# A change to a kernel

A Trainium2 kernel in raw Bass. Each change is traced through the code before it is run; then its result is given, and at the end why.

## The inputs

From the reference program:

~~~python
kernel_name = 'mk_macaron_d1_jaxref_r4_aebc8a'
_drawn_inputs = setup_inputs
def setup_inputs(seed: int=0):
    np.random.seed(seed)
    _w = jnp.asarray
    def _L0_attn_setup():
        import jax, jax.numpy as jnp
        import numpy as np
        NUM_HEADS = 16
        LN_EPS = 1e-05
        FEAT_EPS = 0.0001
        key = jax.random.key(seed)
        ks = jax.random.split(key, 4)
        B, L, D = (2, 512, 256)
        scale = 0.02
        return {'x': jax.random.normal(ks[0], (B, L, D), dtype=jnp.float32), 'Wqkv': jax.random.normal(ks[1], (3 * D, D), dtype=jnp.float32) * scale, 'bqkv': jnp.zeros((3 * D,), dtype=jnp.float32), 'Wout': jax.random.normal(ks[2], (D, D), dtype=jnp.float32) * scale, 'bout': jnp.zeros((D,), dtype=jnp.float32), 'gamma': jnp.ones((D,), dtype=jnp.float32), 'beta': jnp.zeros((D,), dtype=jnp.float32)}
    _L0_attn_in = _L0_attn_setup()
    def _L0_ffn_setup():
        import jax, jax.numpy as jnp
        import numpy as np
        BLOCK = 16
        _GRID = jnp.array([0.0, 0.5, 1.0, 1.5, 2.0, 3.0, 4.0, 6.0], dtype=jnp.float32)
        _MID = jnp.array([0.25, 0.75, 1.25, 1.75, 2.5, 3.5, 5.0], dtype=jnp.float32)
        def fp4_quant_dequant(x):
            shape = x.shape
            xb = x.reshape(shape[:-1] + (shape[-1] // BLOCK, BLOCK))
            scale = jnp.max(jnp.abs(xb), axis=-1, keepdims=True) / 6.0
            scale = jnp.maximum(scale, jnp.float32(1e-12))
            xn = xb / scale
            idx = jnp.searchsorted(_MID, jnp.abs(xn))
            q = _GRID[idx] * jnp.sign(xn) * scale
            return q.reshape(shape)
        def fp4_linear(x, w):
            xq = fp4_quant_dequant(x)
            wq = fp4_quant_dequant(w)
            return jnp.einsum('bsk,nk->bsn', xq, wq)
        key = jax.random.key(seed)
        k1, k2, k3, k4 = jax.random.split(key, 4)
        H, I = (256, 704)
        x = jax.random.normal(k1, (4, 1024, H), dtype=jnp.float32)
        w_gate = jax.random.normal(k2, (I, H), dtype=jnp.float32) * 0.02
        w_up = jax.random.normal(k3, (I, H), dtype=jnp.float32) * 0.02
        w_down = jax.random.normal(k4, (H, I), dtype=jnp.float32) * 0.02
        return {'x': x, 'w_gate': w_gate, 'w_up': w_up, 'w_down': w_down}
    _L0_ffn_in = _L0_ffn_setup()
    _d = {'L0_attn_x': _L0_attn_in['x'], 'L0_attn_Wqkv': _L0_attn_in['Wqkv'], 'L0_attn_bqkv': _L0_attn_in['bqkv'], 'L0_attn_Wout': _L0_attn_in['Wout'], 'L0_attn_bout': _L0_attn_in['bout'], 'L0_attn_gamma': _L0_attn_in['gamma'], 'L0_attn_beta': _L0_attn_in['beta'], 'L0_ffn_w_gate': _L0_ffn_in['w_gate'], 'L0_ffn_w_up': _L0_ffn_in['w_up'], 'L0_ffn_w_down': _L0_ffn_in['w_down']}
    _x0 = _d['L0_attn_x']
    _d['L0_attn_x'] = jax.random.normal(jax.random.fold_in(jax.random.key(seed), 1), (16, 1024, 256), dtype=_x0.dtype)
    del _x0
    return _d
def setup_inputs(seed=0):
    import zlib
    import numpy as np
    out = dict(_drawn_inputs(seed))
    spreads = {'L0_attn_bqkv': (0.0, 0.1),
     'L0_attn_bout': (0.0, 0.1),
     'L0_attn_gamma': (1.0, 0.2),
     'L0_attn_beta': (0.0, 0.1)}
    factors = {'L0_ffn_w_gate': 3.281, 'L0_ffn_w_up': 3.259, 'L0_ffn_w_down': 3.286}
    for name, (base, spread) in spreads.items():
        noise = np.random.default_rng([zlib.crc32(name.encode()), seed]).standard_normal(out[name].shape)
        drawn = base * np.exp(spread * noise) if base else spread * noise
        out[name] = jnp.asarray(drawn.astype(out[name].dtype))
    for name, factor in factors.items():
        out[name] = (out[name] * factor).astype(out[name].dtype)
    return out
~~~

## The kernel

This version passes the check below. Parts that the changes do not touch are left out, as marked.

~~~python
from contextlib import ExitStack
from dataclasses import dataclass
from typing import Callable
import math
import concourse.bass as bass
from concourse import mybir
F32 = mybir.dt.float32
F16 = mybir.dt.float16
BF16 = mybir.dt.bfloat16
I16 = mybir.dt.int16
I32 = mybir.dt.int32
ALU = mybir.AluOpType
ACT = mybir.ActivationFunctionType
AXX = mybir.AxisListType.X
RMAX = bass.bass_isa.ReduceOp.max
P = 128
D = 256
DC = D // P
INNER = 704
SUB = P // 2
BLK = 16
XB = D // BLK
HB = INNER // BLK
HEADS, E = 16, 16
# ... lines 25 to 36 left out
def blocks(ap):
    return ap.rearrange("p (b k) -> p b k", k=BLK)
def over_block(ap, n):
    return ap.unsqueeze(2).to_broadcast([ap.shape[0], n, BLK])
def column(ap, t):
    return ap[:, bass.ds(t, 1)]
def valid(t, n):
# ... lines 44 to 56 stand in the diff
    def loop_end(n_ahead, begin, turn):
        return begin + (N - n_ahead - begin) // turn * turn
# ... lines 59 to 72 stand in the diff
def macaron(nc, x, wqkv, bqkv, wout, bout, gamma, beta, wg, wu, wd, out):
    B, L, _ = x.shape
    N = B * L // P
    CH = L // P
    x_t = x.rearrange("b (c p) d -> (b c) p d", p=P)
    out_t = out.rearrange("b (c p) d -> (b c) p d", p=P)
    with ExitStack() as whole:
# ... lines 80 to 88 left out
        unscale = sbuf("unscale", [P, 4])
# ... lines 90 to 95 left out
        A = attention_constants(sbuf, N)
        area = (nc.sbuf_base + 31) // 32 * 32
        sbuf("stage_area", [P, (nc.sbuf_usable_end - nc.sbuf_base) // 4 - 16])
        def at(name, offset, shape, dt=F32):
            return nc.alloc_sbuf_tensor_at(name, shape, dt, offset=area + offset)
# ... lines 101 to 112 left out
        def _(sp):
# ... lines 114 to 122 left out
            in_order(sp, ffn_step, -5, -4)
            of_attn.load_v(sp, 4, 8)
            in_order(sp, ffn_step, -4, -3)
            of_attn.load_rows(sp)
            in_order(sp, ffn_step, -3, 1)
            in_order(sp, ffn_step, 1, 2)
            of_ffn.turn_hi(sp)
            of_ffn.turn_lo(sp)
# ... lines 131 to 137 stand in the diff
            sp.wait_ge(stored, 16 * N)
        @block.vector
        def _(dve):
            ffn_step = of_ffn_0.vector
# ... lines 142 to 144 left out
            in_order(dve, ffn_step, -6, -3)
# ... lines 146 to 159 left out
            of_attn.powers(dve)
            of_ffn.values(dve, 2)
            in_order(dve, ffn_step, 0, 1)
            of_ffn.lower(dve, 2)
# ... lines 164 to 170 stand in the diff
            ffn_step = of_ffn_0.gpsimd
            of_ffn.gpsimd(pool)
            of_attn.gpsimd(pool)
            in_order(pool, ffn_step, -6, -4)
            of_ffn.quotients(pool, 0)
            of_ffn.quotients(pool, 1)
            in_order(pool, ffn_step, -4, -1)
# ... lines 178 to 265 left out
def prepare_ffn(nc, sem, scratch, wg, wu, wd, wgu_hi, wgu_lo, wd_hi, wd_lo, unscale, ident, ident16, minus_half, eps, minus_one, offsets):
    COLS = DC * INNER
    NB = COLS // BLK
# ... lines 269 to 271 left out
    with ExitStack() as scope:
        names = ("gate", "up", "down")
        taken = 0
        def sb(shape, dt=F32):
            nonlocal taken
            cols = math.prod(shape[1:]) * (1 if dt == F32 else 0.5)
            first, taken = taken, taken + -(-int(cols) // 8) * 8
# ... lines 279 to 281 left out
        scale, inv = [[sb([P, NB]) for _ in names] for _ in range(2)]
        quarter = [sb([P, COLS], I16) for _ in names]
# ... lines 284 to 293 left out
        ps = scope.enter_context(nc.psum_tensor("ps_prep", [P, 5, 1024], F16))
# ... lines 295 to 297 left out
        step, top_ready, top_turned = sem("prep_step"), sem("prep_top"), sem("prep_top_turned")
# ... lines 299 to 354 left out
        def powers(dve, first, end):
            at = slice(first, end)
# ... lines 357 to 386 left out
        for n, dst in ((0, wgu_hi), (1, wgu_lo)):
            for w in GATE_UP:
                for a, b in ((0, RT // 2 + 1), (RT // 2 + 1, RT)):
                    src = [(hi, lo)[n][w][:, t * P:(t + 1) * P] for t in range(a, b)]
                    at = slice(w * INNER + a * SUB, w * INNER + b * SUB)
# ... lines 392 to 400 left out
        def tensor_gate_up(pe):
            for s, (w, n, src, _) in enumerate(sets):
# ... lines 403 to 410 left out
                for j, a in enumerate(src):
                    last = nc.tensor.transpose(ps[:, s % 3, j * P:(j + 1) * P], a, ident16[:])
                last.then_inc(set_turned, 1)
            drained(pe)
        def turn_hi(sp):
            sp.wait_ge(hi_ready, DOWN + 1)
            for t in range(DC):
                at = slice(t * P, (t + 1) * P)
# ... lines 419 to 452 left out
X_AHEAD = 4
W = INNER + D
def ffn_places(**first):
    places, at = {}, 45696
# ... lines 457 to 467 left out
def ffn(nc, S, T, at, N, half, x_sb, x_t, out_t, wgu_hi, wgu_lo, wd_hi, wd_lo, unscale, minus_half, eps, minus_one, offsets,
        x_loaded, attn_added, stored):
    base, round_base = half * N, half * (N + X_AHEAD)
    with ExitStack() as scope:
# ... lines 472 to 474 left out
        def pair(name, shape, dt=F32):
            return [at(f"ffn{half}_{name}{j}", place[name][j], shape, dt) for j in range(2)]
# ... lines 477 to 483 left out
        scale = pair("scale", [P, W // BLK])
        y = sb("y", [P, W])
        quarter = sb("quarter", [P, W], I16)
# ... lines 487 to 506 left out
        def ready(eng, name, t, k=1, per=1):
            eng.wait_ge(S[name], (t + base) * per + k)
        def freed(eng, name, t, bufs, per=1):
            before = t + base - bufs + 1
            if not (isinstance(before, int) and before <= 0):
                eng.wait_ge(S[name], before * per)
# ... lines 513 to 519 left out
        def round_freed(eng, name, r, bufs):
            before = r + X_AHEAD + round_base - bufs + 1
            if not (isinstance(before, int) and before <= 0):
                eng.wait_ge(S[name], before)
        def in_round(r):
            if not valid(r, N) and not valid(r + X_AHEAD, N):
                return None
            return slice(0 if valid(r, N) else INNER, W if valid(r + X_AHEAD, N) else INNER)
        def blocks_in(cols):
            return slice(cols.start // BLK, cols.stop // BLK)
        def load(sp, t):
            if not (isinstance(t, int) and t == 0):
# ... lines 532 to 538 stand in the diff
                load(sp, tl)
            if valid(tx, N):
                ready(sp, "x_split", tx)
                sp.sem_inc(S["turn"], 1)
                freed(sp, "up_done", tx, 2)
                sp.sem_inc(S["turn"], 1)
                sp.dma_start_transpose(xT[par][:], x_hl[par][:]).then_inc(S["xT" + even_odd], 16)
            if valid(th, N):
                ready(sp, "h_split", th)
                sp.sem_inc(S["turn"], 1)
                freed(sp, "down_done", th, 2)
                sp.sem_inc(S["turn"], 1)
                sp.dma_start_transpose(hT[par][:], h_hl[par][:]).then_inc(S["hT" + even_odd], 16)
            if half == 1 and valid(to, N):
# ... lines 553 to 559 stand in the diff
            if valid(th, N):
                ready(dve, "up_done", th)
                ready(dve, "silu", th)
                nc.vector.scalar_tensor_tensor(hx[par][:, 0:INNER], ps_gu[par][:, INNER:2 * INNER], unscale[:, 1:2], silu[:], ALU.mult, ALU.mult).then_inc(S["h"], 1)
            if front:
# ... lines 565 to 568 left out
                nc.vector.tensor_reduce(amax[:, blocks_in(front)], blocks(hx[par][:, front]), AXX, ALU.max, apply_absolute_value=True).then_inc(S["amax"], 1)
            if front:
# ... lines 571 to 573 left out
                at = blocks_in(front)
                nc.vector.tensor_scalar(scale[par][:, at], amax[:, at], 1.0 / (6.0 * HALF_MIN), MIN_SCALE / HALF_MIN, ALU.mult, ALU.max).then_inc(S["scale"], 1)
# ... lines 576 to 587 left out
            if back:
# ... lines 589 to 593 left out
                nc.vector.tensor_scalar(q[oth][:, back].bitcast(I16), odd[:, back].bitcast(I16), TO_CODE, TO_CODE, ALU.add, ALU.subtract).then_inc(S["q"], 1)
            if front:
                round_ready(dve, "inv", i)
                round_freed(dve, "quarter", i, 1)
                nc.vector.tensor_tensor(blocks(y[:, front]), blocks(hx[par][:, front]), over_block(inv[:, at], at.stop - at.start), ALU.mult).then_inc(S["y"], 1)
            if valid(tx, N):
                ready(dve, "x_scale_hi", tx)
                nc.vector.tensor_tensor(x_scale_lo[par][:], scale[par][:, HB:], x_scale_hi[par][:], ALU.subtract).then_inc(S["x_scale_lo"], 1)
            if valid(th - 1, N):
                ready(dve, "h_scale_hi", th - 1)
                nc.vector.scalar_tensor_tensor(h_scale_lo[oth][:], scale[oth][:, 0:HB], h_rpow2[oth][:], h_scale_hi[oth][:], ALU.mult, ALU.subtract).then_inc(S["h_scale_lo"], 1)
            if valid(th, N):
                ready(dve, "h_top", th)
                freed(dve, "h_unscale", th, 2)
                nc.vector.tensor_scalar(h_pow2[par][:].bitcast(I32), h_top[:].bitcast(I32), EXP_MASK, None, ALU.bitwise_and).then_inc(S["h_pow2"], 1)
# ... lines 609 to 615 stand in the diff
                ready(pool, "var", ts)
                freed(pool, "xn", ts, 2)
                nc.gpsimd.tensor_tensor(rstd[oth][:], var[oth][:], eps[:], ALU.add).then_inc(S["var_eps"], 1)
                ready(pool, "var_eps", ts)
                nc.gpsimd.tensor_tensor(rstd[oth][:], rstd[oth][:], minus_half[:, 0:1], ALU.pow).then_inc(S["rstd"], 1)
            if valid(ts, N):
                ready(pool, "rstd", ts)
            if valid(tx, N):
                round_ready(pool, "q", i - 2)
                ready(pool, "x_scale_lo", tx)
                turned_before(pool, "xT", tx, par)
                nc.gpsimd.tensor_tensor(blocks(x_hl[par][:, 0:D]), blocks(q[par][:, INNER:]), over_block(x_scale_hi[par][:], XB), ALU.mult)
            if valid(ts, N):
                nc.gpsimd.tensor_scalar(shift[oth][:], neg_mean[oth][:], 16.0, rstd[oth][:], ALU.mult, ALU.mult).then_inc(S["shift"], 1)
            if valid(tx, N):
                nc.gpsimd.tensor_tensor(blocks(x_hl[par][:, D:]), blocks(q[par][:, INNER:]), over_block(x_scale_lo[par][:], XB), ALU.mult).then_inc(S["x_split"], 1)
            if valid(th, N):
                round_ready(pool, "q", i - 2)
                ready(pool, "h_scale_lo", th)
# ... lines 635 to 641 stand in the diff
            if valid(tg, N):
                ready(act, "gate_done", tg)
                freed(act, "h", tg, 1)
                nc.scalar.activation(silu[:], ps_gu[par][:, 0:INNER], ACT.Silu, scale=unscale[:, 0:1]).then_inc(S["silu"], 1)
            if back:
                round_ready(act, "y", i - 1)
                round_freed(act, "odd", i - 1, 1)
                nc.scalar.activation(quarter[:, back], y[:, back], ACT.Identity, bias=offsets[:, 0:1], scale=4.0 / HALF_MIN).then_inc(S["quarter"], 1)
            if valid(tm, N):
                if half == 1 and isinstance(tm, int) and tm == 0:
                    for even_odd in ("_even", "_odd"):
                        act.wait_ge(T["xT" + even_odd], N * 8)
                if half == 0:
                    act.wait_ge(x_loaded, (tm + 1) * 16)
                else:
                    act.wait_ge(attn_added, tm + 1)
                freed(act, "shift", tm, 2)
                nc.scalar.activation(scaled_x[:], x_sb[:, tm, :], ACT.Copy, scale=-1.0 / (16.0 * D), accum_out=neg_mean[par][:]).then_inc(S["neg_mean"], 1)
            if valid(tm, N):
                ready(act, "neg_mean", tm)
                freed(act, "var_eps", tm, 2)
            if valid(ts, N):
                ready(act, "h_rpow2", ts)
                freed(act, "h_split", ts, 2)
                nc.scalar.activation(h_scale_hi[oth][:], scale[oth][:, 0:HB], ACT.Copy, scale=h_rpow2[oth][:]).then_inc(S["h_scale_hi"], 1)
                nc.scalar.activation(column(h_unscale, ts), h_pow2[oth][:], ACT.Copy, scale=unscale[:, 2:3]).then_inc(S["h_unscale"], 1)
            if valid(tm, N):
                nc.scalar.activation(squares[par][:], x_sb[:, tm, :], ACT.Square, bias=neg_mean[par][:], scale=1.0 / 16.0, accum_out=var[par][:]).then_inc(S["var"], 1)
            if valid(tn, N):
                if half == 1 and isinstance(tn, int) and tn < 2:
                    act.wait_ge(T["v_done"], N)
                    act.wait_ge(T["k_odd"], N + tn - 1)
                ready(act, "shift", tn)
                round_freed(act, "y", i + 1, 2)
            if back:
                round_ready(act, "quarter", i - 1)
                round_freed(act, "q", i - 1, 1)
                if half == 1 and isinstance(i, int) and i == 1 - X_AHEAD:
                    act.wait_ge(T["num_done"], N)
# ... lines 681 to 687 stand in the diff
                    pe.wait_ge(T["kv_first"], N)
                    pe.wait_ge(T["o_ready"], N)
                turned(pe, "xT", tg, par)
                freed(pe, "silu", tg, 2)
                freed(pe, "h", tg, 2)
                terms = [(c, wgu_hi, c % DC) for c in range(2 * DC)] + [(c, wgu_lo, c) for c in range(DC)]
                for s, (a, b) in enumerate(GU_SLICES):
                    for n, (c, w, k) in enumerate(terms):
                        last = nc.tensor.matmul(ps_gu[par][:, a:b], xT[par][:, c, :], w[:, k, a:b], start=(n == 0), stop=(n == len(terms) - 1))
                    if s == 1:
                        last.then_inc(S["gate_done"], 1)
                last.then_inc(S["up_done"], 1)
            if valid(td, N):
                if half == 1 and isinstance(td, int) and td == 0:
                    pe.wait_ge(T["z_gamma"], N)
                turned(pe, "hT", td, par)
                freed(pe, "added", td, 1)
                terms = [(c, wd_hi) for c in range(HLC)] + [(c, wd_lo) for c in range(HIC)]
                for n, (c, w) in enumerate(terms):
                    last = nc.tensor.matmul(ps_down[:, 0:D], hT[par][:, c, :], w[:, c, :], start=(n == 0), stop=(n == len(terms) - 1))
# ... lines 708 to 714 stand in the diff
VW = E + 1
QT = 3 * DC
@dataclass
class Constants:
    w_hi: object
    w_lo: object
    unscale: object
# ... lines 722 to 736 left out
def attention_constants(sbuf, N):
    def sb(name, shape, dt=F32):
        return sbuf("attn_" + name, shape, dt)
    return Constants(sb("w_hi", [P, QT + DC, DC, P], F16), sb("w_lo", [P, QT + DC, DC, P], F16), sb("unscale", [P, 2]), sb("o_scale", [P, 3]), sb("one", [P, 1]),
                     sb("rows", [P, 3, D]), sb("causal", [P, SUB]), sb("diag", [P, DC, 2 * PAIRS]), sb("even", [P, 1]), sb("odd", [P, 1]),
# ... lines 742 to 748 stand in the diff
def attention(nc, S, at, N, x_sb, A, ident, minus_half, eps, F, attn_added, set_up):
    unscale, o_scale, one, rows, causal, diag, even, odd, of_pair, of_pair_eps, eps2, own, ones3, bout3, feat_eps, keep = (
        A.unscale, A.o_scale, A.one, A.rows, A.causal, A.diag, A.even, A.odd, A.of_pair, A.of_pair_eps, A.eps2, A.own, A.ones3, A.bout3, A.feat_eps, A.keep)
    with ExitStack() as scope:
        def sb(name, shape, dt=F32):
            return at("attn_" + name, ATTN_PLACES[name], shape, dt)
        def pair(name, shape, dt=F32):
            return [at(f"attn_{name}{j}", ATTN_PLACES[name][j], shape, dt) for j in range(2)]
# ... lines 757 to 760 left out
        rstd = pair("rstd", [P, 2])
        shift = pair("shift", [P, 1])
        xn = sb("xn", [P, D])
        x_hl = pair("x_hl", [P, 2 * D], F16)
        xT = pair("xT", [P, 2 * DC, P], F16)
        expo = pair("expo", [P, 2 * DC, P])
        q_feat = pair("q_feat", [P, DC, P])
# ... lines 768 to 775 stand in the diff
        before = pair("before", [P, DC, PAIRS, VW])
        den, rden = sb("den", [P, HEADS]), sb("rden", [P, HEADS])
        o = sb("o", [P, D])
        o_hl = pair("o_hl", [P, 2 * D], F16)
        oT = pair("oT", [P, 2 * DC, P], F16)
# ... lines 781 to 784 left out
        ps_sc = psum("ps_sc", [P, 2, DC, 2, 2, SUB])
# ... lines 786 to 788 left out
        def ready(eng, name, t, k=1, per=1):
            eng.wait_ge(S[name], t * per + k)
        def freed(eng, name, t, bufs, per=1):
            before = t - bufs + 1
            if not (isinstance(before, int) and before <= 0):
                eng.wait_ge(S[name], before * per)
        def last_turned(eng, name):
# ... lines 796 to 803 stand in the diff
        def half_state(s):
            return (ps_kT_first, ps_v_second)[s][:, D:D + WIDE]
        def by_head(ap):
# ... lines 807 to 830 stand in the diff
                freed(sp, "proj_done", to, 2)
                sp.sem_inc(S["turn"], 1)
                sp.dma_start_transpose(oT[oth][:], o_hl[oth][:]).then_inc(S["oT" + even_odd], 16)
            if valid(tx, N):
                ready(sp, "x_split", tx)
                sp.sem_inc(S["turn"], 1)
# ... lines 837 to 843 stand in the diff
                if isinstance(ts, int) and ts == 0:
                    dve.wait_ge(S["consts"], CONSTS)
                dve.wait_ge(F["added"], ts + 1)
# ... lines 847 to 849 left out
            if valid(tz, N):
                ready(dve, "proj_done", tz)
                freed(dve, "z_stats", tz, 1)
                if not (isinstance(tz, int) and tz < 2):
                    dve.wait_ge(S["rstd"], tz + 5)
# ... lines 855 to 861 stand in the diff
            if valid(ts, N):
                ready(dve, "sums", ts)
            if valid(ta, N):
# ... lines 865 to 868 left out
            if valid(tz, N):
                nc.vector.bn_aggr(mv[oth][:, 2:4], z_bn6[:]).then_inc(S["z_stats"], 1)
# ... lines 871 to 876 left out
                nc.vector.scalar_tensor_tensor(by_head(before[par][:]), by_head(mid[oth][:]), column(keep, i), by_head(second[:]), ALU.mult, ALU.add).then_inc(S["before"], 1)
# ... lines 878 to 882 left out
                nc.vector.tensor_scalar(den[:].rearrange("p (g h) -> p g h", g=2), num[:, :, :, E], 4.0 * FEAT_EPS, o_scale[:, 2:3], ALU.add, ALU.mult).then_inc(S["den"], 1)
# ... lines 884 to 886 left out
            if valid(tm, N):
                ready(dve, "den", tm)
                nc.vector.reciprocal(rden[:], den[:]).then_inc(S["rden"], 1)
            if valid(tm, N):
# ... lines 891 to 894 left out
                nc.vector.tensor_tensor(o[:].rearrange("p (g h e) -> p g h e", g=2, e=E), num[:, :, :, 0:E],
                                        rden[:].rearrange("p (g h) -> p g h", g=2).unsqueeze(3).to_broadcast([P, 2, HEADS // 2, E]), ALU.mult).then_inc(S["o_ready"], 1)
            if valid(i, N) and not (isinstance(i, int) and i == N - 1):
                ready(dve, "kv_done", i)
                freed(dve, "before", i, 1)
                nc.vector.scalar_tensor_tensor(by_head(second[:]), half_state(1).rearrange("p (h w) -> p h w", w=VW), column(keep, i + 1), own_head(), ALU.mult, ALU.mult).then_inc(S["kv_second"], 1)
            if valid(i, N):
                ready(dve, "kv_done", i)
                freed(dve, "mid", i, 1)
# ... lines 904 to 917 stand in the diff
                pool.wait_ge(set_up, 5)
            if isinstance(tn, int) and tn == 0:
                pool.wait_ge(S["consts"], CONSTS)
# ... lines 921 to 923 left out
            if valid(i, N):
                ready(pool, "feat", i)
                freed(pool, "scores_done", i, 2)
                pool.sem_inc(S["turn"], 1)
                k = expo[par][:, DC:2 * DC, :].rearrange("p c (s t) -> p c s t", s=2)
                nc.gpsimd.tensor_scalar(k_eo[par][:, :, :, 0, :], k, FEAT_EPS, even[:], ALU.add, ALU.mult).then_inc(S["k_even"], 1)
                nc.gpsimd.tensor_scalar(k_eo[par][:, :, :, 1, :], k, FEAT_EPS, odd[:], ALU.add, ALU.mult).then_inc(S["k_odd"], 1)
            if valid(to, N):
                ready(pool, "o_hi", to)
                nc.gpsimd.tensor_tensor(o_hl[par][:, D:], o[:], o_hl[par][:, 0:D], ALU.subtract).then_inc(S["o_split"], 1)
# ... lines 934 to 938 left out
                nc.gpsimd.tensor_tensor(by_head(mid[oth][:]), by_head(before[oth][:]), by_head(first[:]), ALU.add).then_inc(S["mid"], 1)
# ... lines 940 to 950 left out
            if valid(tn, N) or valid(tz, N):
                nc.gpsimd.tensor_tensor(rstd[oth][:, both], mv[oth][:].rearrange("p (s two) -> p s two", two=2)[:, both, 1], eps2[:, both], ALU.add).then_inc(S["var"], 1)
                pool.wait_ge(S["var"], i + 4)
                nc.gpsimd.tensor_tensor(rstd[oth][:, both], rstd[oth][:, both], minus_half[:, both], ALU.pow).then_inc(S["rstd"], 1)
            if valid(tn, N):
                pool.wait_ge(S["rstd"], i + 4)
                pool.sem_inc(S["turn"], 1)
# ... lines 958 to 964 stand in the diff
                ready(act, "o_ready", to)
                turned_before(act, "oT", to, par)
                nc.scalar.activation(o_hl[par][:, 0:D], o[:], ACT.Copy).then_inc(S["o_hi"], 1)
            if valid(i, N):
                ready(act, "feat", i)
                freed(act, "num_done", i, 2)
                nc.scalar.activation(q_feat[par][:], expo[par][:, 0:DC, :], ACT.Identity, bias=feat_eps[:]).then_inc(S["q_feat"], 1)
                for j in range(2):
                    last = nc.scalar.activation(q_rows[par][:, :, j, :], expo[par][:, 0:DC, :], ACT.Identity, bias=of_pair_eps[:, j:j + 1], scale=of_pair[:, j:j + 1])
                last.then_inc(S["q_rows"], 1)
            if valid(tf, N):
# ... lines 976 to 978 left out
                ready(act, "qk_done", tf)
                freed(act, "q_feat", tf, 2)
                freed(act, "q_rows", tf, 2)
                freed(act, "k_odd", tf, 2)
                freed(act, "kT_done", tf, 2)
                nc.scalar.activation(expo[oth][:], ps_qk[:], ACT.Relu, bias=one[:], scale=unscale[:, 1:2]).then_inc(S["relu"], 1)
# ... lines 985 to 994 stand in the diff
                ready(act, "kT_done", i)
                freed(act, "kv_done", i, 1)
                if isinstance(i, int) and i == 0:
                    act.wait_ge(F["h_split"], N)
                nc.scalar.activation(k_nat[:], ps_kT, ACT.Identity, bias=feat_eps[:]).then_inc(S["k_nat"], 1)
            if valid(tn, N):
                ready(act, "shift", tn)
                freed(act, "x_split", tn, 1)
                nc.scalar.activation(xn[:], x_sb[:, tn, :], ACT.Identity, bias=shift[oth][:], scale=rstd[oth][:, 0:1]).then_inc(S["xn"], 1)
            if valid(tn, N):
                ready(act, "xn", tn)
                turned_before(act, "xT", tn, oth)
# ... lines 1007 to 1013 stand in the diff
                if isinstance(tf, int) and tf == 0:
                    pe.wait_ge(S["consts"], CONSTS)
                    pe.wait_ge(S["w_turned"], 64)
                    pe.wait_ge(F["h"], N)
                turned(pe, "xT", tf, oth)
                freed(pe, "feat", tf, 1)
                terms = three_terms(xT[oth])
                for col in range(2 * DC):
                    for n, (aT, w, k) in enumerate(terms):
                        last = nc.tensor.matmul(ps_qk[:, col, :], w[:, col, k], aT, start=(n == 0), stop=(n == len(terms) - 1))
                last.then_inc(S["qk_done"], 1)
            if valid(i, N):
                ready(pe, "feat", i)
                freed(pe, "kv_first", i, 1)
                for c in range(DC):
                    last = nc.tensor.transpose(ps_kT[:, c * P:(c + 1) * P], expo[par][:, DC + c, :], ident[:])
                last.then_inc(S["kT_done"], 1)
            if valid(tf, N):
                if valid(i, N):
                    ready(pe, "v_nat", i)
                    if not (isinstance(i, int) and i == 0):
                        pe.wait_ge(S["kv_second"], i)
                for n, (aT, w, k) in enumerate(terms):
                    last = nc.tensor.matmul(ps_v.rearrange("p (t m) -> p t m", t=DC), aT, w[:, 2 * DC:QT, k], start=(n == 0), stop=(n == len(terms) - 1))
                last.then_inc(S["v_done"], 1)
            if valid(tn, N):
                if isinstance(tn, int) and tn == 0:
                    pe.wait_ge(F["y"], N + X_AHEAD)
                ready(pe, "mid", tn)
# ... lines 1043 to 1049 stand in the diff
                ready(pe, "k_odd", i)
# ... lines 1051 to 1063 stand in the diff
                            last = nc.tensor.matmul(num[half(s), g, c * PAIRS:(c + 1) * PAIRS, :], q_feat[oth][half(g), c, half(s)], st[oth][half(g), c],
                                                    start=False, stop=True, skip_group_check=True)
                last.then_inc(S["num_done"], 1)
            if valid(i, N):
                for c in range(DC):
# ... lines 1069 to 1075 stand in the diff
                pe.sem_inc(S["turn"], 1)
                ready(pe, "v_nat", i + 1 if valid(tf, N) else i)
                if not valid(tf, N):
                    pe.wait_ge(S["kv_second"], N - 1)
                pe.sem_inc(S["turn"], 1)
                for c in range(DC):
# ... lines 1082 to 1088 stand in the diff
            if valid(to, N):
                if isinstance(to, int) and to == 0:
                    pe.wait_ge(F["added"], N)
                turned(pe, "oT", to, par)
                freed(pe, "z_gamma", to, 1)
                nc.tensor.matmul(ps_z[:, 0:D], ones3[:], bout3[:], start=True, stop=False)
                terms = three_terms(oT[par])
                for n, (aT, w, k) in enumerate(terms):
                    last = nc.tensor.matmul(ps_z[:, 0:D].rearrange("p (t m) -> p t m", t=DC), aT, w[:, QT:, k], start=False, stop=(n == len(terms) - 1))
                last.then_inc(S["proj_done"], 1)
        return Programs(sync_step, vector_step, gpsimd_step, scalar_step, tensor_step)
CONSTS = 14
def prepare_attention(nc, sem, S, scratch, CH, wqkv, bqkv, wout, bout, gamma, beta, ident, top, all_powers_at, A):
    unscale, o_scale, rows, diag, of_pair, eps2, bout3, keep = A.unscale, A.o_scale, A.rows, A.diag, A.of_pair, A.eps2, A.bout3, A.keep
    taken = 0
    def sb(shape, dt=F32):
        nonlocal taken
        cols = math.prod(shape[1:]) * (1 if dt == F32 else 0.5)
        first, taken = taken, taken + -(-int(cols) // 8) * 8
# ... lines 1108 to 1118 left out
    step, top_ready, scaled, split = sem("qkv_step"), sem("qkv_top"), sem("qkv_scaled"), sem("qkv_split")
# ... lines 1120 to 1141 left out
    def turn(sp, k):
# ... lines 1143 to 1145 left out
        at = slice(k // 2 * n, (k // 2 + 1) * n)
# ... lines 1147 to 1167 left out
    def masks(act):
        act.wait_ge(causal_ready, 1)
        for a in range(2):
            at = slice(a * SUB, (a + 1) * SUB)
# ... lines 1172 to 1186 left out
    def tops(dve):
# ... lines 1188 to 1192 left out
        for w, at in enumerate(parts):
            last = nc.vector.tensor_reduce(top[:, w:w + 1], raw_all[:, at], AXX, ALU.max, apply_absolute_value=True)
# ... lines 1195 to 1220 left out
        for w, at in enumerate(parts):
# ... lines 1222 to 1225 left out
        for w, at in enumerate(parts):
# ... lines 1227 to 1269 left out
~~~

## The check

Each version is built for the chip and then run in the instruction-level simulator with its race detector on. The run must end, and the outputs must be finite and agree with the reference within bounds. A version can fail by a data race, a semaphore race, a deadlock, NaN or inf, wrong values, a read of memory that it has not written, or a refusal by the build. The simulator fills memory that was never written with NaN and refuses most reads of bytes that still belong to an earlier tile.

## Change 1, to the kernel above

~~~diff
--- before.py
+++ after.py
@@ -44,13 +44,14 @@
     return not isinstance(t, int) or 0 <= t < n
 TURN = 8
 ATTN_TURN = 4
+PHASES = 4
 def in_order(eng, step, first, end):
     for i in range(first, end):
-        step(eng, i, i % 2)
+        step(eng, i, i % PHASES)
 def in_turns(eng, step, first, end, turn):
     with eng.Fori(first, end - turn + 1, turn) as i:
         for k in range(turn):
-            step(eng, i + k, (first + k) % 2)
+            step(eng, i + k, (first + k) % PHASES)
 FIRST, DEPTH = 12, 6
 def stages(eng, N, ffn_0, attn, ffn_1, ffn_ahead=6):
     first, ahead = FIRST, 4
@@ -59,14 +60,14 @@
     in_turns(eng, ffn_0, first, loop_end(ffn_ahead, first, TURN), TURN)
     in_order(eng, ffn_0, loop_end(ffn_ahead, first, TURN), N + DEPTH - 2 * ahead - 1)
     for k in range(2 * ahead + 1):
-        ffn_0(eng, N + DEPTH - 2 * ahead - 1 + k, (k + 1) % 2)
-        attn(eng, k - ahead, k % 2)
+        in_order(eng, ffn_0, N + DEPTH - 2 * ahead - 1 + k, N + DEPTH - 2 * ahead + k)
+        in_order(eng, attn, k - ahead, k - ahead + 1)
     attn_end = loop_end(ahead, ahead + 1, ATTN_TURN)
     in_turns(eng, attn, ahead + 1, attn_end, ATTN_TURN)
     in_order(eng, attn, attn_end, N + ahead - 7)
     for k in range(7):
-        attn(eng, N + ahead - 7 + k, (N + ahead - 7 + k) % 2)
-        ffn_1(eng, k - 6, k % 2)
+        in_order(eng, attn, N + ahead - 7 + k, N + ahead - 6 + k)
+        in_order(eng, ffn_1, k - 6, k - 5)
     in_order(eng, ffn_1, 1, first)
     in_turns(eng, ffn_1, first, loop_end(6, first, TURN), TURN)
     in_order(eng, ffn_1, loop_end(6, first, TURN), N + DEPTH)
@@ -131,7 +132,7 @@
             in_order(sp, ffn_step, 2, 8)
             for k in range(4):
                 of_attn.turn(sp, k)
-                ffn_step(sp, 8 + k, k % 2)
+                in_order(sp, ffn_step, 8 + k, 9 + k)
             of_ffn.drained(sp)
             of_attn.turned(sp)
             stages(sp, N, ffn_step, of_attn_steps.sync, of_ffn_1.sync, 9)
@@ -164,7 +165,7 @@
             in_order(dve, ffn_step, 1, 3)
             for k in range(9):
                 of_attn.bias(dve, k)
-                ffn_step(dve, 3 + k, (3 + k) % 2)
+                in_order(dve, ffn_step, 3 + k, 4 + k)
             stages(dve, N, ffn_step, of_attn_steps.vector, of_ffn_1.vector)
         @block.gpsimd
         def _(pool):
@@ -532,7 +533,8 @@
                 sp.wait_ge(x_loaded, t * 16)
                 sp.sem_inc(S["turn"], 1)
             sp.dma_start(x_sb[:, t, :], x_t[t]).then_inc(x_loaded, 16)
-        def sync_step(sp, i, par):
+        def sync_step(sp, i, phase):
+            par = phase % 2
             tx, th, tl, to = i + 2, i - 2, i + 9, i - 6
             even_odd = ("_even", "_odd")[par]
             if half == 0 and valid(tl, N):
@@ -553,7 +555,8 @@
                 ready(sp, "added", to)
                 sp.sem_inc(S["turn"], 1)
                 sp.dma_start(out_t[to], x_sb[:, to, :]).then_inc(stored, 16)
-        def vector_step(dve, i, par):
+        def vector_step(dve, i, phase):
+            par = phase % 2
             oth = 1 - par
             th, tx, ta = i, i + X_AHEAD, i - 4
             front, back = in_round(i), in_round(i - 1)
@@ -609,7 +612,8 @@
             if valid(th, N):
                 ready(dve, "h_pow2", th)
                 nc.vector.tensor_scalar(h_rpow2[par][:].bitcast(I32), h_pow2[par][:].bitcast(I32), -1.0, RPOW2_BITS, ALU.mult, ALU.add).then_inc(S["h_rpow2"], 1)
-        def gpsimd_step(pool, i, par):
+        def gpsimd_step(pool, i, phase):
+            par = phase % 2
             th, tx, ts = i - 2, i + 2, i + 5
             oth = 1 - par
             if valid(ts, N):
@@ -635,7 +639,8 @@
                 turned_before(pool, "hT", th, par)
                 nc.gpsimd.tensor_tensor(blocks(h_hl[par][:, 0:INNER]), blocks(q[par][:, 0:INNER]), over_block(h_scale_hi[par][:], HB), ALU.mult)
                 nc.gpsimd.tensor_tensor(blocks(h_hl[par][:, INNER:]), blocks(q[par][:, 0:INNER]), over_block(h_scale_lo[par][:], HB), ALU.mult).then_inc(S["h_split"], 1)
-        def scalar_step(act, i, par):
+        def scalar_step(act, i, phase):
+            par = phase % 2
             oth = 1 - par
             tg, ts, tm, tn = i, i - 1, i + 6, i + 5
             back = in_round(i - 1)
@@ -681,7 +686,8 @@
                 nc.scalar.activation(odd[:, back], quarter[:, back], ACT.Identity, bias=offsets[:, 1:2], scale=HALF_MIN / 4.0).then_inc(S["odd"], 1)
             if valid(tn, N):
                 nc.scalar.activation(hx[oth][:, INNER:], x_sb[:, tn, :], ACT.Identity, bias=shift[oth][:], scale=rstd[oth][:]).then_inc(S["xn"], 1)
-        def tensor_step(pe, i, par):
+        def tensor_step(pe, i, phase):
+            par = phase % 2
             tg, td = i, i - 4
             if valid(tg, N):
                 if half == 1 and isinstance(tg, int) and tg == 0:
@@ -708,7 +714,7 @@
                 last.then_inc(S["down_done"], 1)
         return Programs(sync_step, vector_step, gpsimd_step, scalar_step, tensor_step)
 ATTN_SEMS = ("sums", "stats", "var", "rstd", "shift", "xn", "x_hi", "x_split", "turn", "xT_even", "xT_odd", "qk_done", "relu", "exp", "feat", "k_even", "k_odd",
-             "q_feat", "q_rows", "v_done", "v_nat", "v_eo_even", "v_eo_odd", "kT_done", "k_nat", "scores_done", "masked", "kv_done", "kv_first", "kv_second",
+             "q_feat", "q_rows", "v_done", "v_nat", "kT_done", "k_nat", "scores_done", "masked", "kv_done", "kv_first", "kv_second",
              "mid", "before", "num_done", "den", "rden", "o_ready", "o_hi", "o_split", "oT_even", "oT_odd", "proj_done",
              "z_sums", "z_stats", "z_gamma", "x_beta", "consts", "w_turned")
 PAIRS = P // (2 * E)
@@ -742,7 +748,7 @@
                      sb("of_pair", [P, 2]), sb("of_pair_eps", [P, 2]), sb("eps2", [P, 2]), sb("own", [P, DC, PAIRS]), sb("ones3", [P, P], BF16), sb("bout3", [P, D], BF16),
                      sb("feat_eps", [P, 1]), sb("keep", [P, N]))
 ATTN_PLACES = {"o": 8352, "oT": (1024, 2048), "o_hl": (9376, 4096), "mid": (5632, 6176), "before": (6720, 7264), "first": 7808, "second": 11264, "k_nat": 12352, "zg": 13376,
-               "k_eo": (15104, 17152), "scores": 19200, "v_nat": (23296, 24384), "v_eo": (25472, 27648), "q_feat": (29824, 30848), "q_rows": (31872, 33920),
+               "k_eo": (15104, 17152), "scores": 19200, "v_nat": (23296, 24384, 27648, 28736), "q_feat": (29824, 30848), "q_rows": (31872, 33920),
                "expo": (35968, 38016), "xT": (40064, 41088), "x_hl": (42112, 43136), "xn": 44160,
                "bn6": 45184, "z_bn6": 45216, "mv": (45248, 45280), "rstd": (45376, 45408), "shift": (45440, 45472),
                "den": 45568, "rden": 45632}
@@ -768,8 +774,7 @@
         q_rows = pair("q_rows", [P, DC, 2, P])
         k_eo = pair("k_eo", [P, DC, 2, 2, SUB])
         k_nat = sb("k_nat", [P, D])
-        v_nat = pair("v_nat", [P, 2, HEADS // 2, VW])
-        v_eo = pair("v_eo", [P, 2, 2, HEADS // 2, VW])
+        v_nat = [at(f"attn_v_nat{j}", ATTN_PLACES["v_nat"][j], [P, 2, HEADS // 2, VW]) for j in range(PHASES)]
         scores = sb("scores", [P, 2, DC, 2, 2, SUB])
         first, second = sb("first", [P, DC, PAIRS, VW]), sb("second", [P, DC, PAIRS, VW])
         mid = pair("mid", [P, DC, PAIRS, VW])
@@ -796,8 +801,6 @@
             eng.wait_ge(F[name], N * 8)
         def half(s):
             return slice(s * SUB, (s + 1) * SUB)
-        def quarter(u):
-            return slice(u * SUB // 2, (u + 1) * SUB // 2)
         ps_kT, ps_v = ps_kT_first[:, 0:D], ps_v_second[:, 0:D]
         WIDE = DC * PAIRS * VW
         num = ps_num[:, :, 0:WIDE].rearrange("p g (h w) -> p g h w", w=VW)
@@ -807,24 +810,15 @@
             return ap.rearrange("p c k w -> p (c k) w")
         def own_head():
             return own[:].rearrange("p c k -> p (c k)").unsqueeze(2).to_broadcast([P, DC * PAIRS, VW])
-        def placed(eng, t, par):
-            eng.wait_ge(S[("v_eo_even", "v_eo_odd")[par]], (t - par) * 32 + 64)
         def turned(eng, name, t, par):
             eng.wait_ge(S[name + ("_even", "_odd")[par]], (t - par) * 8 + 16)
         def turned_before(eng, name, t, par):
             if not (isinstance(t, int) and t < 2):
                 turned(eng, name, t - 2, par)
-        def sync_step(sp, i, par):
-            tx, tv, to, oth = i + 3, i + 1, i - 1, 1 - par
+        def sync_step(sp, i, phase):
+            par = phase % 2
+            tx, to, oth = i + 3, i - 1, 1 - par
             even_odd = ("_even", "_odd")[oth]
-            if valid(tv, N):
-                ready(sp, "v_nat", tv)
-                sp.sem_inc(S["turn"], 1)
-                freed(sp, "num_done", tv, 2)
-                sp.sem_inc(S["turn"], 1)
-                for s in range(2):
-                    for a in range(2):
-                        sp.dma_start(v_eo[oth][half(a), s, a], v_nat[oth][half(s), a]).then_inc(S["v_eo" + even_odd], 16)
             if valid(to, N):
                 ready(sp, "o_split", to)
                 sp.sem_inc(S["turn"], 1)
@@ -837,7 +831,8 @@
                 freed(sp, "v_done", tx, 2)
                 sp.sem_inc(S["turn"], 1)
                 sp.dma_start_transpose(xT[oth][:], x_hl[oth][:]).then_inc(S["xT" + even_odd], 16)
-        def vector_step(dve, i, par):
+        def vector_step(dve, i, phase):
+            par = phase % 2
             oth = 1 - par
             ts, tf, tm, tz, ta = i + 4, i + 1, i - 1, i - 3, i - 4
             if valid(ts, N):
@@ -855,7 +850,7 @@
                 nc.vector.bn_stats(z_bn6[:], ps_z[:, 0:D]).then_inc(S["z_sums"], 1)
             if valid(tm, N):
                 ready(dve, "scores_done", tm)
-                nc.vector.tensor_tensor(scores[:].rearrange("p g c s j q -> p (g c s j) q"), ps_sc[:].rearrange("p g c s j q -> p (g c s j) q"),
+                nc.vector.tensor_tensor(scores[:].rearrange("p g c a j q -> p (g c a j) q"), ps_sc[:].rearrange("p g c a j q -> p (g c a j) q"),
                                         causal[:].unsqueeze(1).to_broadcast([P, 4 * PAIRS, SUB]), ALU.mult).then_inc(S["masked"], 1)
             if valid(tz, N):
                 ready(dve, "z_sums", tz)
@@ -904,14 +899,14 @@
                 if isinstance(i, int) and i == 0:
                     last_turned(dve, "hT_even")
                 nc.vector.tensor_tensor(by_head(first[:]), half_state(0).rearrange("p (h w) -> p h w", w=VW), own_head(), ALU.mult).then_inc(S["kv_first"], 1)
-        def gpsimd_step(pool, i, par):
+        def gpsimd_step(pool, i, phase):
+            par = phase % 2
             oth = 1 - par
             tn, tx, tm, to, tb, tz = i + 3, i + 2, i - 1, i - 2, i - 3, i - 3
             if isinstance(i, int) and i == -1:
                 pool.wait_ge(F["q"], N + X_AHEAD)
-                for j in range(2):
+                for j in range(PHASES):
                     nc.gpsimd.memset(v_nat[j][:], 1.0).then_inc(set_up, 1)
-                    nc.gpsimd.memset(v_eo[j][:], 0.0).then_inc(set_up, 1)
             if isinstance(i, int) and i == 1:
                 last_turned(pool, "hT_even")
                 nc.gpsimd.memset(before[0][:], 0.0).then_inc(set_up, 1)
@@ -958,7 +953,8 @@
                 nc.gpsimd.tensor_scalar(shift[oth][:], mv[oth][:, 0:1], -1.0, rstd[oth][:, 0:1], ALU.mult, ALU.mult).then_inc(S["shift"], 1)
             if valid(tb, N):
                 nc.gpsimd.tensor_tensor(x_sb[:, tb, :], x_sb[:, tb, :], rows[:, 2, :], ALU.add).then_inc(S["x_beta"], 1)
-        def scalar_step(act, i, par):
+        def scalar_step(act, i, phase):
+            par = phase % 2
             oth = 1 - par
             tn, tf, to = i + 3, i + 1, i - 2
             if valid(to, N):
@@ -985,10 +981,7 @@
                 if isinstance(tf, int) and tf == 0:
                     act.wait_ge(set_up, 4)
                 ready(act, "v_done", tf)
-                freed(act, "kv_done", tf, 2)
-                if not (isinstance(tf, int) and tf < 2):
-                    placed(act, tf - 2, oth)
-                nc.scalar.activation(v_nat[oth][:].rearrange("p a j w -> p (a j) w")[:, :, 0:E], blocks(ps_v), ACT.Copy, scale=unscale[:, 0:1]).then_inc(S["v_nat"], 1)
+                nc.scalar.activation(v_nat[(phase + 1) % PHASES][:].rearrange("p a j w -> p (a j) w")[:, :, 0:E], blocks(ps_v), ACT.Copy, scale=unscale[:, 0:1]).then_inc(S["v_nat"], 1)
                 ready(act, "relu", tf)
                 nc.scalar.activation(expo[oth][:], expo[oth][:], ACT.Exp, scale=-1.0).then_inc(S["exp"], 1)
             if valid(i, N):
@@ -1007,7 +1000,8 @@
                 nc.scalar.activation(x_hl[oth][:, 0:D - 1], xn[:, 0:D - 1], ACT.Copy).then_inc(S["x_hi"], 1)
         def three_terms(aT):
             return [(aT[:, c], w, c % DC) for c, w in [(c, A.w_hi) for c in range(2 * DC)] + [(c, A.w_lo) for c in range(DC)]]
-        def tensor_step(pe, i, par):
+        def tensor_step(pe, i, phase):
+            par = phase % 2
             oth = 1 - par
             tf, tn, to = i + 1, i - 1, i - 2
             if valid(tf, N):
@@ -1043,7 +1037,6 @@
                 if not (isinstance(tn, int) and tn == 0):
                     pe.wait_ge(S["before"], tn)
                 ready(pe, "q_feat", tn)
-                placed(pe, tn, oth)
                 ready(pe, "masked", tn)
                 freed(pe, "o_ready", tn, 1)
             if valid(i, N):
@@ -1051,13 +1044,14 @@
                 ready(pe, "q_rows", i)
                 freed(pe, "masked", i, 1)
             if valid(tn, N):
+                pe.sem_inc(S["turn"], 1)
                 for c in range(DC):
-                    for r in range(PAIRS):
-                        for u in range(4):
-                            s, m = u // 2, u % 2
-                            h = c * PAIRS + r % 2 * 2
-                            nc.tensor.matmul(num[quarter(u), r // 2, h:h + 2, :], scores[:, r // 2, c, s, r % 2, quarter(m)], v_eo[oth][:, s, :, c * PAIRS + r, :],
-                                             start=(c == 0 and r % 2 == 0), stop=False, skip_group_check=True)
+                    for g in range(2):
+                        for h in range(PAIRS):
+                            j, a = h // 2, h % 2
+                            for s in range(2):
+                                nc.tensor.matmul(num[half(s), g, c * PAIRS + h, :], scores[half(s), g, c, a, j, :], v_nat[(phase - 1) % PHASES][half(s), a, c * PAIRS + g * 2 + j, :],
+                                                 start=(c == 0 and h == 0), stop=False, skip_group_check=True)
                 for c in range(DC):
                     for s, st in enumerate((before, mid)):
                         for g in range(2):
@@ -1069,7 +1063,7 @@
                     for s in range(2):
                         for a in range(2):
                             for g in range(2):
-                                last = nc.tensor.matmul(ps_sc[half(a), g, c, s], k_eo[par][half(g), c, s, a], q_rows[par][half(g), c, :, half(s)], start=True, stop=True)
+                                last = nc.tensor.matmul(ps_sc[half(s), g, c, a], k_eo[par][half(g), c, s, a], q_rows[par][half(g), c, :, half(s)], start=True, stop=True)
                 last.then_inc(S["scores_done"], 1)
             if valid(i, N):
                 ready(pe, "k_nat", i)
@@ -1082,7 +1076,7 @@
                     for g in range(2):
                         for s in range(2):
                             j = c * PAIRS + g * 2
-                            own_v = v_nat[par][half(s), :, j:j + 2, :].rearrange("p a j w -> p j a w")
+                            own_v = v_nat[phase][half(s), :, j:j + 2, :].rearrange("p a j w -> p j a w")
                             last = nc.tensor.matmul(half_state(s)[half(g), c * PAIRS * VW:(c + 1) * PAIRS * VW].rearrange("p (j a w) -> p j a w", a=2, w=VW),
                                                     k_nat[half(s), c * P + g * SUB:c * P + (g + 1) * SUB], own_v, start=True, stop=True)
                 last.then_inc(S["kv_done"], 1)
~~~

### Trace

1. Hunks in order.
- `PHASES = 4`; `in_order`/`in_turns` pass `i % 4`, `(first + k) % 4`.
- `stages` and the two set-up loops call `in_order` instead of passing a parity.
- All ten step functions take `phase` and set `par = phase % 2`.
- `v_eo_even/odd` semaphores dropped.
- `ATTN_PLACES`: `v_nat` has four places, `v_eo` none.
- `quarter`, `placed` and the SP copies into `v_eo` removed.
- Axis rename in the mask multiply.
- Pool memsets: four of `v_nat`.
- ACT writes `v_nat[(phase+1)%4]`, two waits removed.
- PE: `placed` removed, `sem_inc` added, `num` matmuls read `scores` and `v_nat[(phase-1)%4]` by halves.
- `ps_sc[half(s), g, c, a]` replaces `[half(a), g, c, s]`.
- kv matmuls read `v_nat[phase]`.

2. Phases. N = 16·1024/128 = 128. `TURN` 8 and `ATTN_TURN` 4 are multiples of 4, so `(first + k) % 4` equals the real index mod 4 on every trip. FFN loop: first 12. Attention loop: begins at 5, `loop_end` = 5 + 119//4·4 = 121. Interleaved parities: ffn_0 index 125+k, old `(k+1)%2`, equal. Attention k−4, old `k%2`, equal; Python gives −1 % 4 = 3, so step −1 writes `v_nat[0]` for tf = 0. ffn_1 k−6, 8+k and 3+k match too. Tile t uses slot t%4 in the ACT write (step t−1), the kv read (step t) and the `num` read (step t+1).

3. Places. One `v_nat` is 2·8·17·4 = 1088 bytes. Slots: 23296–24384, 24384–25472, 27648–28736, 28736–29824, where `q_feat` begins. The new slots lie in old `v_eo[1]` (27648 + 2176 = 29824). No overlap arises.

4. First writes. Pool memsets all four slots to 1.0 at i = −1, after `F["q"]` reaches N + X_AHEAD, the wait that also guarded the `v_eo` memsets over these bytes. Four increments remain, so `act.wait_ge(set_up, 4)` and `pool.wait_ge(set_up, 5)` count correctly. ACT writes columns 0:E; column E keeps 1.0. PE reads follow `ready(pe, "v_nat", i)`, which follows ACT's `set_up` wait. The FFN place table is left out, so aliases of 25472–27648 cannot be traced; the attention side no longer touches them.

5. Removed waits on ACT: `freed(act, "kv_done", tf, 2)` and `placed(act, tf-2)`. Can the write of slot tf%4 overtake reads of tile tf−4? Those reads are kv matmuls at PE step tf−4 and `num` matmuls at PE step tf−3. ACT keeps `ready(act, "v_done", tf)`, incremented at PE step tf−1. The Trainium skill, "TensorE: Matmul & The Clock Gate", states matmuls start and end in program order, so both reads (moving operands) ended earlier. An explicit chain exists too. At step tf−2 PE waits `freed(pe, "o_ready", tf-3, 1)`, meaning `o_ready` ≥ tf−3, tile tf−4's `o`, whose DVE op reads `num`. For tf = 8: `o_ready` ≥ 5 at step 6, before `v_done` = 9 at step 7. For kv: `pe.wait_ge(S["kv_second"], i)` at i = 7 needs DVE's `ready(dve, "kv_done", 6)`. Tiles 0–3 are first uses. Did `kv_done` guard the later `Exp`? `expo[oth]` is guarded by its four `freed` lines and `relu`; kv matmuls do not read it.

6. Removed `placed(pe, tn, oth)`. `num` for tn reads `v_nat` of tn at step tn+1. PE waited `ready(pe, "v_nat", i + 1 if valid(tf, N) else i)` at step tn, covering tile tn. For tn = 127 at step 128, step 127 waited `v_nat` ≥ 128. The read is ordered.

7. Removed SP waits: `v_nat` tv and `num_done`. The remaining transposes keep `o_split`/`proj_done` and `x_split`/`v_done`. The transpose into `oT[oth]` at 1024/2048 for to = 0 follows `o_split`, far down the attention chain. The `xT` transposes of steps −3 and −2 never had the removed waits. `turn` is incremented by SP, Pool and PE with no printed wait on it, so changed counts alter no wait.

8. Score layout. `ps_sc` is [P, g, c, 2, j, SUB]: 1024 fp32, one bank per g. The new write is [half(s), g, c, a] = 64 keys of half s × (j, 64 queries). The stationary operand `k_eo[half(g), c, s, a]` and the moving `q_rows[half(g), c, :, half(s)]` are unchanged. Row tile g writes bank g, as before. The output starts at partition 0 or 64. Every region is written once with `start=True, stop=True`; nothing accumulates.

9. Mask. `causal` is [P, SUB], broadcast over 16 groups. Previously partition half a held keys of half s; now half s holds them. Both need key (p mod 64) ≤ query, the same for either half. The body of `masks` is left out; its loop `for a in range(2)` over halves fits that. The DVE rename changes only letters.

10. Head mapping. Old: the output pair `h:h+2` with h = 4c + 2j took moving `v_eo[:, s, :, 4c + r]`, r = 2g + j, whose a axis gives head 4c + 2j + a from `v_nat[half(s), a, 4c+2g+j]` against scores of parity a. New: h = 2j + a, output `num[half(s), g, 4c + h]`, scores (a, j), `v_nat[half(s), a, 4c+2g+j]`. These are identical. Shapes: stationary [64 keys, 64 queries], moving [64, 17], both starting at partition 64s; output [64, 17] at 64s.

11. Written-bits. `start=(c == 0 and h == 0)` fires for each g and s, clearing bank g on the quadrants of half s. `num` is indexed by g on a leading axis of `ps_num`; its declaration is left out, and the old starts per `r // 2` also cleared per g. Later heads find clear bits and overwrite. State matmuls (`start=False`) add on columns 0:136, all written. c = 1 matmuls land on disjoint columns. The sums hold.

12. Bank conflict. New `num` matmuls alternate s innermost: row tile 0 writes bank g partitions 0–63, row tile 64 writes bank g partitions 64–127, back to back without a wait. The old ones used all 128 rows. The Trainium skill, "PSUM — Partial Sum Buffer", quotes the vendor that different row tiles cannot access one bank at once. Its measured error is for one bank × quadrant, and it reports different quadrants of one bank running clean for engine pairs. These writes occupy disjoint quadrants. The kv matmuls send row tile s to separate tensors, and the state matmuls send row tile g to bank g, so this pattern is new. At the joins: the last new matmul (row 64, bank 1, half 1) precedes the state matmul with s = 0, g = 0 (row 0, bank 0). The next one is row 64, bank 1, half 0. The following s = 1, g = 0 writes bank 0 half 1, last written by row tile 64 ten matmuls earlier. Likewise s = 0, g = 1 (row 64) writes bank 1 half 0, last written by row tile 0 three matmuls earlier, unwaited. That is one bank × quadrant from two row tiles, with an intervening same-row matmul partly serialising them.

13. Weighing. Indices, counts, places and written-bits close; the `v_nat` reuse closes on `ready(act, "v_done", tf)`. The riskiest access is step 12: unwaited writes from different row tiles into one `num` bank, kept apart only by `half(s)` and PE program order. That is a possible conflict, not a certain one. The forecast is a pass, with a bank conflict as the main alternative.

Verdict before the run: it passes the check (chance of passing: 62 in 100).

### Result

The version failed with a data race.

~~~text
PsumBankConflict: PSUM bank conflict (core 0): PE WRITE(attn_ps_num) and the earlier PE WRITE(attn_ps_num) both use PSUM bank 6, partitions 0-31, and nothing orders them: the earlier instruction is PE instruction #4660 and engine PE is only synchronized with PE instructions through #4597. PSUM collision: two Tensor Engine matmuls from different row tiles (stationary operands at SBUF partitions 0 and 64, tiling mode 64x64) write the same PSUM bank quadrant (partitions 0-63 and 0-63) without ordering. The PE array runs different row tiles of one tiling mode concurrently; on trn2 this is NRT error 1004 (PSUM_COLLISION) at 4 or more fp32 columns per matmul and silently wrong sums at 1-2 columns.
Prior Instruction I-10356 :  PE Matmult out=[dt.float32@attn_ps_num_set+631:[[1024, 64], [1, 17]]] in=[dt.float32@attn_v_nat0_156_set+255:[[272, 64], [1, 17]], dt.float32@attn_scores_160_set+960:[[1024, 64], [1, 64]]] start_tensor_calc=False stop_tensor_calc=False tile_size=(64, 64) tile_position=(0, 0) 
Current Instruction I-10359 :  PE Matmult out=[dt.float32@attn_ps_num_set+512:[[1024, 64], [1, 68]]] in=[dt.float32@attn_before0_165_set+8704:[[136, 64], [1, 68]], dt.float32@attn_q_feat0_149_set+16384:[[256, 64], [1, 64]]] start_tensor_calc=False stop_tensor_calc=True tile_size=(64, 64) tile_position=(64, 0) 
~~~

## Trying a fix

Step 12 found this: the current write, `tile_position=(64, 0)` at offset 512, is the c = 0, s = 0, g = 1 state matmul; the prior at 631, `(0, 0)`, is the last s = 0 score matmul. PE needs a completion wait between the loops, covering all joins.

~~~diff
--- before.py
+++ after.py
@@ -716,5 +716,5 @@
 ATTN_SEMS = ("sums", "stats", "var", "rstd", "shift", "xn", "x_hi", "x_split", "turn", "xT_even", "xT_odd", "qk_done", "relu", "exp", "feat", "k_even", "k_odd",
              "q_feat", "q_rows", "v_done", "v_nat", "kT_done", "k_nat", "scores_done", "masked", "kv_done", "kv_first", "kv_second",
-             "mid", "before", "num_done", "den", "rden", "o_ready", "o_hi", "o_split", "oT_even", "oT_odd", "proj_done",
+             "mid", "before", "num_own", "num_done", "den", "rden", "o_ready", "o_hi", "o_split", "oT_even", "oT_odd", "proj_done",
              "z_sums", "z_stats", "z_gamma", "x_beta", "consts", "w_turned")
 PAIRS = P // (2 * E)
@@ -1051,6 +1051,8 @@
                             j, a = h // 2, h % 2
                             for s in range(2):
-                                nc.tensor.matmul(num[half(s), g, c * PAIRS + h, :], scores[half(s), g, c, a, j, :], v_nat[(phase - 1) % PHASES][half(s), a, c * PAIRS + g * 2 + j, :],
-                                                 start=(c == 0 and h == 0), stop=False, skip_group_check=True)
+                                last = nc.tensor.matmul(num[half(s), g, c * PAIRS + h, :], scores[half(s), g, c, a, j, :], v_nat[(phase - 1) % PHASES][half(s), a, c * PAIRS + g * 2 + j, :],
+                                                        start=(c == 0 and h == 0), stop=False, skip_group_check=True)
+                last.then_inc(S["num_own"], 1)
+                ready(pe, "num_own", tn)
                 for c in range(DC):
                     for s, st in enumerate((before, mid)):
~~~

The last score matmul completes after the earlier ones, and PE waits for `num_own` ≥ tn + 1 before any state matmul, so both crossed row tiles are ordered. The count rises once per tile, to 128. The semaphore total stays one below the original, since two names were dropped. `S` is likely built from `ATTN_SEMS`. The main risk is a second fault hidden behind the first, such as in the four-slot reuse or the new score layout. Chance of passing: 83 in 100.

The patched version passed the check.

The run confirms that a completion wait between the `num` loops clears the conflict, and that `S` takes the new name `num_own`; it was not run on a chip. The patch cures the fault and keeps the direct `v_nat` reads. It gives up overlap between the loops: the s = 0, g = 0 state matmul keeps its row tile and needs no such wait, so the wait could stand just before the s = 0, g = 1 one.

## Why change 1 failed

The Trainium skill, "PSUM — Partial Sum Buffer", gives the deciding rule: TensorE writes from different row tiles of one tiling mode into one bank × quadrant collide unless software orders them. Before the change the first group took `scores[:, r // 2, c, s, r % 2, quarter(m)]` on all 128 rows with 32 output partitions, a different tiling mode, which likely kept the pair outside that rule. By the message's column rule these writes, 17 and 68 columns wide, would raise the error on trn2.

The trace in hindsight. Step 12 named the exact pair, "s = 0, g = 1 (row 64) writes bank 1 half 0, last written by row tile 0 three matmuls earlier, unwaited", then softened it with "an intervening same-row matmul partly serialising them". Step 13 called it "a possible conflict, not a certain one", "kept apart only by `half(s)` and PE program order". A missing wait holds on every schedule, so the failure followed from the printed code. `half(s)` did not separate this pair: both write partitions 0–63.

One count was off: bank 0 half 1 was last written by row tile 64 eleven matmuls before the s = 1, g = 0 state matmul, not ten. The alternating s writes in disjoint quadrants remain in the patched version; the simulator accepts them, which settles nothing about the chip.

To carry over. When a change turns full-row matmuls into row-tiled ones, list row tile, bank and quadrant for them and for the neighbouring matmuls on the same PSUM tensor. Two row tiles of one tiling mode on one bank × quadrant need a semaphore wait that shows the completion of the earlier matmul, for example one on that matmul's increment or on that of a matmul issued after it, as in the patch, or an explicit drain; PE program order and intervening matmuls do not supply it.
